# A change to a kernel

A Trainium2 kernel in raw Bass. Each change is traced through the code before it is run; then its result is given, and at the end why.

## The inputs

From the reference program:

~~~python
kernel_name = 'mk_adaln_d2_jaxref_r8_c07ac4'
~~~

The reference program's inputs, by name, type and shape:

~~~text
L0_attn_x: float32 [4, 512, 256]
L0_attn_w0: float32 [2, 128, 128]
L0_attn_w1: float32 [2, 128, 128]
L0_attn_w2: float32 [2, 128, 128]
L0_attn_W_qkv: float32 [256, 768]
L0_attn_W_lr: float32 [256, 6]
L0_attn_b_lr: float32 [6]
L0_attn_W_proj: float32 [256, 256]
L0_attn_onorm_w: float32 [128]
L0_ffn_SU_ug: float32 [256]
L0_ffn_SU_dp: float32 [1024]
L0_ffn_Wscale_ug: float32 [2048]
L0_ffn_Wscale_dp: float32 [256]
L0_ffn_W_up: float32 [1024, 256]
L0_ffn_W_gate: float32 [1024, 256]
L0_ffn_W_down: float32 [256, 1024]
L0_c: float32 [4, 256]
L0_wmod: float32 [256, 1536]
L1_attn_Wqkv: float32 [256, 3136]
L1_attn_Wk_up: float32 [64, 768]
L1_attn_Wv_up: float32 [64, 512]
L1_attn_Wo: float32 [2048, 256]
L1_ffn_switch_w: float32 [8, 65536]
L1_ffn_switch_b: float32 [8]
L1_ffn_w1: float32 [8, 16, 16]
L1_ffn_b1: float32 [8, 16]
L1_ffn_w2: float32 [8, 16, 16]
L1_ffn_b2: float32 [8, 16]
L1_ffn_w3: float32 [256, 256]
L1_ffn_b3: float32 [256]
L1_c: float32 [4, 256]
L1_wmod: float32 [256, 1536]
~~~

## The kernel

This version passes the check below. Parts that the changes do not touch are left out, as marked.

~~~python
from contextlib import ExitStack
import numpy as np
import concourse.bass as bass
from concourse import mybir
ALU = mybir.AluOpType
ACT = mybir.ActivationFunctionType
AX_X = mybir.AxisListType.X
F32 = mybir.dt.float32
BF16 = mybir.dt.bfloat16
P = 128
B, L, D = 4, 512, 256
KT = D // P
HD = 128
H = D // HD
C = 64
NCH = L // C
PAIRS = B // 2
NT = B * L // P
INTER = 1024
MT = INTER // P
LN_EPS = 1e-5
BASE_LR_INV = float(np.log(np.expm1(0.01)))
NH, NKV, LORA, ROPE, NOPE, DV = 16, 4, 64, 64, 128, 128
# ... lines 24 to 34 left out
SHIFT_A, SCALE_A, GATE_A, SHIFT_B, SCALE_B, GATE_B = range(6)
class Beside:
    def sync(self, sp):
        pass
    def tensor(self, pe, n):
        pass
    def scalar(self, act, n):
        pass
    def vector(self, dve, n):
        pass
    def gpsimd(self, pool):
        pass
class Chip:
# ... lines 48 to 65 stand in the diff
    k.ones = k.sbuf("ones", [P, P])
    k.mod = [k.sbuf(f"modT{l}", [P, 6 * KT, B]) for l in range(2)]
# ... lines 68 to 163 stand in the diff
    chunks = k.hT[:].rearrange("p k b l -> p k (b l)").rearrange("p k (t b c) -> p k t b c", t=NCH, b=B)
    with ExitStack() as scope:
        stats = k.sbuf(f"{name}_stats", [P, NT, 6], stack=scope)
        mv = k.sbuf(f"{name}_mv", [P, NT, 2], stack=scope)
        var = k.sbuf(f"{name}_var", [P, NT], stack=scope)
# ... lines 169 to 186 stand in the diff
                        dve.wait_ge(stats_done, NT * before + 4 * g + v + 1)
                        nc.vector.bn_aggr(mv[:, 4 * g + v, :], stats[:, 4 * g + v, :]).then_inc(mv_done, 1)
                    dve.wait_ge(mv_done, NT * before + 4 * g + 4)
                    nc.vector.tensor_scalar(var[:, 4 * g:4 * g + 4], mv[:, 4 * g:4 * g + 4, 1], LN_EPS, None, ALU.add)\
                        .then_inc(var_done, 1)
                sums(0)
                for g, tiles in enumerate(groups):
                    if g + 1 < 4:
                        sums(g + 1)
                    beside.vector(dve, g)
                    dve.wait_ge(rstd_done, 4 * before + g + 1)
                    if g >= 2:
                        dve.wait_ge(turned, 2 * 4 * before + 2 * (g - 1))
                    for v, n in enumerate(tiles):
                        nc.vector.tensor_scalar(xn[:, g % 2, v, :], x_tiles[n], mv[:, 4 * g + v, 0:1], rstd[:, 4 * g + v:4 * g + v + 1],
                                                ALU.subtract, ALU.mult).then_inc(xn_done, 1)
# ... lines 203 to 208 stand in the diff
                        .then_inc(rstd_done, 1)
                beside.gpsimd(pool)
            @block.tensor
# ... lines 212 to 217 stand in the diff
                            pe.wait_ge(taken, 2 * 4 * before + 2 * (g - 2) + kt + 1)
                        for v in range(4):
                            mm = nc.tensor.transpose(bank[2 * (g % 2) + kt][:, P * v:P * v + P],
                                                     xn[:, g % 2, v, P * kt:P * kt + P], k.eye[:])
                        mm.then_inc(turned, 1)
                beside.tensor(pe, 4)
            @block.scalar
            def _(act):
                for g in range(4):
                    beside.scalar(act, g)
                    for kt in range(KT):
                        act.wait_ge(turned, 2 * 4 * before + 2 * g + kt + 1)
# ... lines 230 to 236 stand in the diff
                                if by_chunks:
                                    to = chunks[:, kt, 4 * u:4 * u + 4, b, :]
                                else:
                                    to = k.hT[:, kt, b, 4 * C * u:4 * C * u + 4 * C].rearrange("p (v c) -> p v c", v=4)
                                op = nc.scalar.activation(
                                    to, v[:, :, j, :], ACT.Identity, scale=scale[:, s, b:b + 1], bias=shift[:, h, b:b + 1])
                        else:
                            op = nc.scalar.activation(k.hT[:, kt, g, :], src[:], ACT.Identity,
# ... lines 245 to 307 stand in the diff
    Q = 2 * 3
    W = U * HD
    PH = 10
    G, GT, A, AA, Y, YT, A1, AA1, X2, WN = range(PH)
    ca_b2 = NS_C * NS_A / (NS_B * NS_B)
    MQ = [3 * j + m for m in range(3) for j in range(2)]
# ... lines 314 to 325 stand in the diff
        qkv = sb("qkv", [P, PAIRS, 6, HD])
        sq = sb("qk_square", [P, PAIRS, 4, HD])
        ss_qk, n_qk, r_qk = (sb(n, [P, PAIRS * 4]) for n in ("ss_qk", "n_qk", "r_qk"))
        kl0, kl2, vl1 = (sb(n, [P, PAIRS, H, HD]) for n in ("k_lr0", "k_lr2", "v_lr1"))
        qT, qT_next = sb("qT", [P, PAIRS, H, P]), sb("qT_next", [P, PAIRS, H, P])
        kT, vT = sb("kT", [P, PAIRS, H, P]), sb("vT", [P, PAIRS, H, P])
        s_g, s_u, dgba, dhbm, hid, hb_s, t_1, d_g = (sb(n, [P, PAIRS, H, HD]) for n in (
# ... lines 333 to 335 left out
        w_sq = sb("w_sq", [P, Q, W])
        g_rows, w_rows = (sb(n, [P, Q * U]) for n in ("g_rows", "w_rows"))
        g_ss, g_norm, g_normp = (sb(n, [P, Q * U], BF16) for n in ("g_ss", "g_norm", "g_norm_eps"))
        g_r = sb("g_r", [P, Q * U])
        w_n, w_ne, w_i, w_f = (sb(n, [P, Q * U]) for n in ("w_n", "w_ne", "w_i", "w_f"))
        s_o, h_o = sb("out_sigmoid", [P, U * P]), sb("out_silu", [P, U * P])
        hid_o = sb("out_hidden", [P, PAIRS, H, P])
        o_sq = sb("o_sq", [P, W])
        o_ss, o_ms, o_rt, o_r = (sb(n, [P, U]) for n in ("o_ss", "o_ms", "o_root", "o_r"))
# ... lines 345 to 351 stand in the diff
                 "g_rooted", "g_step", "w_squared", "w_reduced", "w_rooted", "w_step", "w_scaled_dve", "w_scaled_pool",
                 "w_scaled_act", "out_summed", "out_sig", "out_silued", "out_hidden", "o_summed", "o_squared", "o_reduced",
                 "o_mean", "o_rooted", "o_inverted", "o_normed", "o_turned", "oT_taken", "proj_summed", "proj_gated_s", "x_added")
        s = {n: k.sem(f"fw_{n}") for n in names}
        made = [k.sem(f"matrices_made{q}") for q in range(Q)]
        taken = [k.sem(f"matrices_taken{q}") for q in range(Q)]
        scaler = {0: "w_scaled_dve", 1: "w_scaled_pool", 2: "w_scaled_act"}
        def bc(ap, n, f):
            return ap.unsqueeze(2).to_broadcast([P, n, f])
        def flat(x, q):
# ... lines 362 to 391 stand in the diff
                for i in range(PAIRS):
                    for kt in range(KT):
                        mm = nc.tensor.matmul(bank[4 + i][:], h_chunk[:, kt, P * i:P * i + P], w_qkv[:, kt, 0:2 * D],
                                              start=(kt == 0), stop=(kt == KT - 1))
                    mm.then_inc(s["qk_summed"], 1)
            def project_v(c):
# ... lines 398 to 401 left out
                mm.then_inc(s["v_summed"], 1)
# ... lines 403 to 413 left out
            def gates(t, first):
                pe.wait_ge(s["qk_taken"], PAIRS * (t + 1))
                pe.wait_ge(s["v_taken"], t + 1)
                if not first:
                    for q in range(Q):
                        pe.wait_ge(taken[q], PH * t)
# ... lines 420 to 475 left out
            def step(t, first=False, last=False):
                def mats(x, q):
                    return [x[:, q, HD * u:HD * u + HD] for u in range(U)]
                def begin(q, ph):
                    pe.wait_ge(taken[q], PH * t + ph)
                def turn(ph, src):
                    for q in range(Q):
                        begin(q, ph)
                        out = bank[q][:, 0:W // 2].bitcast(BF16)
                        for u in range(U):
                            mm = nc.tensor.transpose(out[:, HD * u:HD * u + HD], mats(src, q)[u], k.eye_bf[:])
                        mm.then_inc(made[q], 1)
# ... lines 488 to 499 left out
                if not last:
# ... lines 501 to 504 left out
                    pe.wait_ge(s["qk_acted"], PAIRS * (t + 2))
# ... lines 506 to 509 left out
                if not last:
                    pe.wait_ge(s["v_acted"], t + 2)
                pe.wait_ge(s["g_reduced"], Q * (t + 1))
                nc.tensor.matmul(bank[7][:, 0:Q * U], k.ones[:], g_rows[:], start=True, stop=True).then_inc(s["g_total"], 1)
# ... lines 514 to 556 left out
        def act_program(act):
# ... lines 558 to 589 left out
            def step(t, first=False, last=False):
                def take(ph, out, scale=1.0, half=False):
                    for q in (MQ if ph == G else range(Q)):
                        act.wait_ge(made[q], PH * t + ph + 1)
                        src = bank[q][:, 0:W // 2].bitcast(BF16) if half else bank[q][:]
# ... lines 595 to 654 left out
        def dve_program(dve):
            def copy_h(c):
                if isinstance(c, int):
                    src = tokens[:, :, B * C * c:B * C * c + B * C]
                else:
                    src = tokens[:, :, bass.ds(c * (B * C), B * C)]
                nc.vector.tensor_copy(h_chunk[:], src).then_inc(s["h_copied"], 1)
# ... lines 662 to 718 left out
                    nc.vector.tensor_tensor(s_u[:, i], gh[:, :, 0, :], s_g[:, i], ALU.mult).then_inc(s["silu_done"], 1)
# ... lines 720 to 728 left out
            def step(t, first=False, last=False):
                def scaled(ph, out, half):
                    for q in range(Q):
                        dve.wait_ge(made[q], PH * t + ph + 1)
                        src = bank[q][:, 0:W // 2].bitcast(BF16) if half else bank[q][:]
# ... lines 734 to 813 left out
        def pool_program(pool):
# ... lines 815 to 835 left out
            def step(t, first=False, last=False):
# ... lines 837 to 869 left out
        for half in range(2):
            for i in range(PAIRS):
                sp.dma_start(k.xb[C * half:C * half + C, 2 * i + j], k.x[C * j:C * j + C, half::2, i, :]).then_inc(k.x_moved, 16)
def stage_ffn(k):
    nc, I, bank = k.nc, k.ins, k.bank
    HALF = INTER // 2
# ... lines 876 to 878 left out
    with ExitStack() as scope:
        def sb(name, shape, dtype=F32):
            return k.sbuf(name, shape, dtype, stack=scope)
# ... lines 882 to 889 left out
        with ExitStack() as prep:
            raw, fly = (k.sbuf(n, [P, 2, KT, INTER], stack=prep) for n in ("ug_raw", "ug_butterfly"))
# ... lines 892 to 898 left out
                def sync(self, sp):
                    for dst, name in loads:
                        sp.dma_start(dst, I[name]).then_inc(f_in, 16)
                    move_to_rows(k, sp)
# ... lines 903 to 957 left out
        silu = sb("ffn_silu", [P, 2, L])
        act_t = sb("ffn_act", [P, MT, L])
        gated = sb("ffn_gated", [P, 2, 2, D])
        with nc.Block() as block:
            @block.sync
            def _(sp):
                sp.sem_inc(act_made, 2)
                sp.sem_inc(down_made, 1)
                sp.sem_inc(added, 1)
                for dst, name in k.attn_loads:
                    sp.dma_start(dst[:], I[name]).then_inc(k.attn_in, 16)
# ... lines 969 to 987 left out
            def _(act):
                with act.Fori(0, B) as b:
                    for m in range(MT):
                        act.wait_ge(ug_made, MT * b + m + 1)
                        nc.scalar.activation(silu[:, m % 2, :], bank[2 * (m % 2) + 1][:], ACT.Silu, scale=ws_gate[:, m:m + 1])\
                            .then_inc(silu_made, 1)
            @block.vector
            def _(dve):
                with dve.Fori(0, B) as b:
# ... lines 997 to 1004 left out
                    gate = k.gates[0][:, bass.ds(b, 1), :].to_broadcast([P, 2, D])
# ... lines 1006 to 1009 left out
            def _(pool):
                pool.wait_ge(k.x_moved, 16 * 8)
                with pool.Fori(0, B) as b:
                    for h in range(2):
                        pool.wait_ge(gated_made, 2 * b + h + 1)
                        tile = k.xb[:, bass.ds(b, 1), 2 * h:2 * h + 2, :].rearrange("p a q d -> p (a q) d")
                        nc.gpsimd.tensor_tensor(tile, tile, gated[:, h], ALU.add).then_inc(added, 1)
# ... lines 1017 to 1021 left out
def stage_attention(k):
    nc, I, bank = k.nc, k.ins, k.bank
# ... lines 1024 to 1027 left out
    with ExitStack() as scope:
        def sb(name, shape, dtype=F32):
            return k.sbuf(name, shape, dtype, stack=scope)
# ... lines 1031 to 1043 left out
            def sync(self, sp):
                for dst, name in loads:
                    sp.dma_start(dst[:], I[name]).then_inc(tables_in, 16)
# ... lines 1047 to 1065 left out
            def scalar(self, act, n):
                for m in shares[n]:
                    act.wait_ge(absorbed, m + 1)
                    if m < 4:
                        op = nc.scalar.activation(w_abs[:, m // 2, 4 * (m % 2):4 * (m % 2) + 4, :].rearrange("p a b -> p (a b)"),
                                                  bank[4 + m % 4][:], ACT.Copy, scale=QK_SCALE)
                    else:
                        op = nc.scalar.activation(w_vo[:, 2 * (m - 4):2 * (m - 4) + 2, :].rearrange("p a b -> p (a b)"),
                                                  bank[4 + m % 4][:], ACT.Copy)
                    op.then_inc(absorbed_taken, 1)
            def vector(self, dve, n):
                if n == 4:
                    dve.wait_ge(tables_in, 16 * len(loads))
                    nc.vector.tensor_copy(mask_bf[:], mask[:])
# ... lines 1080 to 1114 left out
        with nc.Block() as block:
            @block.tensor
            def _(pe):
# ... lines 1118 to 1134 left out
                def turn(b, u):
                    q = units[u][2]
                    pe.wait_ge(s["exped"], NU * b + u + 1)
                    for j in range(q + 1):
                        mm = nc.tensor.transpose(bank[5 + u % 2][:, P * j:P * j + P], probs[:, u % 3, P * j:P * j + P], k.eye[:])
                    mm.then_inc(s["turned"], 1)
# ... lines 1141 to 1217 left out
            def _(act):
# ... lines 1219 to 1222 left out
                def take_rows(b, p):
                    act.wait_ge(s["rows_turned"], NP * b + p + 1)
                    if p == 0 and not first(b):
                        act.wait_ge(s["proj_made"], 2 * b)
                    nc.scalar.activation(oT[:, p, :], bank[0][:], ACT.Copy).then_inc(s["oT_taken"], 1)
# ... lines 1228 to 1236 left out
                def units_of(b):
                    for st in range(NU + LW):
                        p, r = divmod(st, UN)
                        if st < NU:
# ... lines 1241 to 1243 left out
                            nc.scalar.activation(probs[:, st % 3, 0:n], score_bank[st % 3][:, 0:n], ACT.Exp,
                                                 bias=neg_max[:, st % 3:st % 3 + 1], accum_out=den[:, h, q:q + 1]).then_inc(s["exped"], 1)
# ... lines 1246 to 1252 left out
            def _(dve):
# ... lines 1254 to 1258 left out
                def rope_sin(j):
                    to = j ^ 1
# ... lines 1261 to 1309 left out
                def finish(b):
                    gate = k.gates[1][:, bass.ds(b, 1), :].to_broadcast([P, 2, D]) if not isinstance(b, int) \
# ... lines 1312 to 1320 left out
            def _(pool):
# ... lines 1322 to 1347 left out
def stage_experts(k):
    nc, I, bank = k.nc, k.ins, k.bank
    S = P // FH
    BE = B * E
    with ExitStack() as scope:
        def sb(name, shape, dtype=F32):
            return k.sbuf(name, shape, dtype, stack=scope)
# ... lines 1355 to 1361 left out
        before = sb("before", [P, E, E])
        scratch = sb("route_products", [P, KT, ROUTE])
        part = sb("route_parts", [P, BE])
# ... lines 1365 to 1380 left out
        e_in, step, summed, exped = (k.sem(f"moe_{n}") for n in ("in", "step", "route_summed", "route_exped"))
# ... lines 1382 to 1384 left out
        def spread(ap, shape, axis):
            return ap.unsqueeze(axis).to_broadcast(shape)
        ins = [(sw, "switch_w"), (sw_b, "switch_b"), (w12[0], "expert_w1"), (w12[1], "expert_w2"), (b12[0], "expert_b1"),
               (b12[1], "expert_b2"), (w3, "w3"), (b3, "b3"), (blocks, "blocks"), (before, "before")]
        sel = []
        with nc.Block() as block:
            @block.sync
            def _(sp):
                for dst, name in ins:
                    sp.dma_start(dst[:], I[name]).then_inc(e_in, 16)
            @block.vector
            def _(dve):
                n = [0]
                def done(op):
                    n[0] += 1
                    op.then_inc(step, 1)
                    dve.wait_ge(step, n[0])
# ... lines 1402 to 1435 left out
            def _(pe):
                pe.wait_ge(step, BE)
                nc.tensor.matmul(bank[0][:, 0:BE], k.ones[:], part[:], start=True, stop=True).then_inc(summed, 1)
            @block.scalar
            def _(act):
                act.wait_ge(step, BE + 3)
                nc.scalar.activation(prob[:], logit[:], ACT.Exp).then_inc(exped, 1)
            @block.gpsimd
            def _(pool):
                pool.wait_ge(e_in, 16 * len(ins))
                nc.gpsimd.tensor_tensor(xg[:], k.gates[2][:], spread(b3[:], [P, B, D], 1), ALU.mult).then_inc(b3_gated, 1)
                pool.wait_ge(b3_gated, 1)
                for b in range(B):
                    nc.gpsimd.tensor_tensor(k.xb[:, b], k.xb[:, b], spread(xg[:, b], [P, QT, D], 1), ALU.add).then_inc(x_ready, 1)
        items = [(b, kt) for b in range(B) for kt in range(KT)]
        with nc.Block() as block:
            @block.tensor
            def _(pe):
# ... lines 1454 to 1488 left out
            def _(act):
                for n, (b, kt) in enumerate(items):
                    for c in range(2):
                        act.wait_ge(up_made, 2 * n + c + 1)
                        if n >= 1:
                            act.wait_ge(down_made, n)
                        nc.scalar.activation(gel[:, c, :], bank[c][:], ACT.Gelu, bias=bias1[:, c, b:b + 1]).then_inc(gelu_done, 1)
            @block.vector
            def _(dve):
                def out(b):
                    for h in range(2):
                        dve.wait_ge(out_made, 2 * b + h + 1)
                        nc.vector.tensor_tensor(gated[:, b, 2 * h:2 * h + 2, :],
                                                bank[4 + 2 * (b % 2) + h][:].rearrange("p (q d) -> p q d", q=2),
                                                spread(k.gates[2][:, b], [P, 2, D], 1), ALU.mult).then_inc(out_gated, 1)
# ... lines 1504 to 1511 left out
            def _(pool):
                for b in range(B):
                    pool.wait_ge(out_gated, 2 * (b + 1))
                    nc.gpsimd.tensor_tensor(gated[:, b], gated[:, b], k.xb[:, b], ALU.add).then_inc(out_done, 1)
            @block.sync
            def _(sp):
                for b in range(B):
                    sp.wait_ge(out_done, b + 1)
                    sp.dma_start(k.out[b].rearrange("(q p) d -> p q d", p=P), gated[:, b]).then_inc(stored, 16)
                sp.wait_ge(stored, 16 * B)
def build(nc, ins, out):
# ... lines 1523 to 1532 stand in the diff
        stage_attention(k)
        stage_layernorm(k, "ln1b", k.row_tiles, 1, SHIFT_B, by_pairs=False)
        stage_experts(k)
def sylvester(n):
    h = np.ones((1, 1), np.float32)
    while len(h) < n:
        h = np.block([[h, h], [h, -h]])
    return h.astype(np.float32)
def rope_tables():
    inv = (1.0 / 10000.0 ** (np.arange(0, ROPE, 2, dtype=np.float32) / np.float32(ROPE))).astype(np.float32)
    angle = np.outer(np.tile(inv, 2), np.arange(L, dtype=np.float32)).astype(np.float32)
    sign = np.repeat(np.array([-1.0, 1.0], np.float32), ROPE // 2)[:, None]
# ... lines 1545 to 1552 left out
def lay_out(a):
    def rows(w):
        return w.reshape(-1, P, w.shape[1]).transpose(1, 0, 2)
    g = {n: np.asarray(v) for n, v in a.items()}
    ins = {}
# ... lines 1558 to 1602 left out
def kernel(**inputs):
# ... lines 1604 to 1607 left out
    ins = {n: nc.dram_tensor(f"in_{n}", v.shape, mybir.dt.from_np(v.dtype), kind="ExternalInput").ap() for n, v in arrays.items()}
# ... lines 1609 to 1612 left out
~~~

## The check

Each version is built for the chip and then run in the instruction-level simulator with its race detector on. The run must end, and the outputs must be finite and agree with the reference within bounds. A version can fail by a data race, a semaphore race, a deadlock, NaN or inf, wrong values, a read of memory that it has not written, or a refusal by the build. The simulator fills memory that was never written with NaN and refuses most reads of bytes that still belong to an earlier tile. The race detector takes semaphore waits and drains, with what follows from them, as order. Queue order serves between TensorE's matmuls and transposes, except in the row-tile case below; on another engine it does not order a compute instruction's write after an earlier compute instruction's read, whatever the distance. It also counts as data races, when nothing orders them, two engines on one PSUM bank and 32-partition quadrant, reads included; two matmuls from different row tiles of one tiling mode into one bank and quadrant; and two Pool instructions in which different Q7 cores both read or both write the same 16 partitions, the cores being counted from each operand's start partition. A wait on an engine's compute instruction covers its earlier compute instructions. Most reads of SBUF or PSUM bytes last written under another tensor's name are refused, padding included.

## Change 1, to the kernel above

~~~diff
--- before.py
+++ after.py
@@ -48,18 +48,18 @@
     def __init__(self, nc, stack, ins, out):
         self.nc, self.stack, self.ins, self.out = nc, stack, ins, out
         self.norms = 0
-        self.norm_sems = {}
+        self.shared_sems = {}
     def sbuf(self, name, shape, dtype=F32, stack=None):
         return (stack or self.stack).enter_context(self.nc.sbuf_tensor(name, shape, dtype))
-    def norm_sem(self, name):
-        if name not in self.norm_sems:
-            self.norm_sems[name] = self.sem(f"norm_{name}")
-        return self.norm_sems[name]
+    def shared_sem(self, name):
+        if name not in self.shared_sems:
+            self.shared_sems[name] = self.sem(name)
+        return self.shared_sems[name]
     def sem(self, name):
         return self.stack.enter_context(self.nc.semaphore(name))
-def stage_load_and_modulate(k):
-    nc, I = k.nc, k.ins
+def allocate_residents(k):
     k.x = k.sbuf("x_pairs", [P, NCH, PAIRS, D])
+    k.pair_tiles = [k.x[:, n // PAIRS, n % PAIRS, :] for n in range(NT)]
     k.hT = k.sbuf("hT", [P, KT, B, L])
     k.eye = k.sbuf("eye", [P, P])
     k.eye_bf = k.sbuf("eye_bf", [P, P], BF16)
@@ -68,96 +68,93 @@
     k.scale1 = [k.sbuf(f"scale1T{l}", [P, 6 * KT, B]) for l in range(2)]
     k.gate_pairs = k.sbuf("gate_pairs", [P, PAIRS, D])
     k.gates = [k.sbuf(f"gate{g}", [P, B, D]) for g in range(3)]
-    k.half = k.sbuf("half", [P, 32])
-    k.neg_half = k.sbuf("neg_half", [P, 32])
-    with ExitStack() as scope:
-        cT = [k.sbuf(f"cT{l}", [P, KT, B], stack=scope) for l in range(2)]
-        sc = [k.sbuf(f"silu_c{l}", [P, KT, B], stack=scope) for l in range(2)]
-        sc_pairs = k.sbuf("silu_c_pairs", [P, KT, B, C], stack=scope)
-        sc_rows = [k.sbuf(f"silu_c_rows{l}", [P, KT, B, P], stack=scope) for l in range(2)]
-        wmod = [k.sbuf(f"wmod{l}", [P, KT, 6 * D], stack=scope) for l in range(2)]
-        g_raw = k.sbuf("g_raw", [P, 3 * B + PAIRS, D], stack=scope)
-        g_sign = k.sbuf("g_sign", [P, 3 * B + PAIRS, D], stack=scope)
-        x_in, c_in, wmod_in, eye_in = (k.sem(n) for n in ("x_in", "c_in", "wmod_in", "eye_in"))
-        k.x_in = x_in
-        consts_set, silu_done, silu_spread = (k.sem(n) for n in ("consts_set", "silu_done", "silu_spread"))
-        mod_summed, mod_taken, gate_step = (k.sem(n) for n in ("mod_summed", "mod_taken", "gate_step"))
-        gate_summed = k.sem("gate_summed")
-        gate_taken = k.sem("gate_taken")
-        bank = k.bank
-        groups = [(0, GATE_A, None, PAIRS, 0)] + [(l, part, sc_rows[l], B, PAIRS + B * g) for g, (l, part) in
-                                                  enumerate(((0, GATE_B), (1, GATE_A), (1, GATE_B)))]
-        with nc.Block() as block:
-            @block.sync
-            def _(sp):
-                for l in range(2):
-                    sp.dma_start(cT[l][:], I[f"cT{l}"]).then_inc(c_in, 16)
-                for l in range(2):
-                    sp.dma_start(wmod[l][:], I[f"wmod{l}"]).then_inc(wmod_in, 16)
-                sp.dma_start(k.eye[:], I["eye"]).then_inc(eye_in, 16)
-                sp.dma_start(k.x[:], I["x"]).then_inc(x_in, 16)
-            @block.scalar
-            def _(act):
-                act.wait_ge(c_in, 32)
-                for l in range(2):
-                    nc.scalar.activation(sc[l][:], cT[l][:], ACT.Silu).then_inc(silu_done, 1)
-            @block.gpsimd
-            def _(pool):
-                nc.gpsimd.memset(k.ones[:], 1.0).then_inc(consts_set, 1)
-                nc.gpsimd.memset(k.half[:], 0.5).then_inc(consts_set, 1)
-                nc.gpsimd.memset(k.neg_half[:], -0.5).then_inc(consts_set, 1)
-            @block.vector
-            def _(dve):
-                dve.wait_ge(eye_in, 16)
-                nc.vector.tensor_copy(k.eye_bf[:], k.eye[:]).then_inc(consts_set, 1)
-                dve.wait_ge(silu_done, 2)
-                nc.vector.tensor_copy(sc_pairs[:], sc[0][:].unsqueeze(3).to_broadcast([P, KT, B, C])).then_inc(silu_spread, 1)
-                for l in range(2):
-                    nc.vector.tensor_copy(sc_rows[l][:], sc[l][:].unsqueeze(3).to_broadcast([P, KT, B, P])).then_inc(silu_spread, 1)
-                for l in range(2):
-                    dve.wait_ge(mod_summed, l + 1)
-                    src = bank[l][:, 0:6 * KT * B].rearrange("p (m b) -> p m b", b=B)
-                    nc.vector.tensor_copy(k.mod[l][:], src).then_inc(mod_taken, 1)
-                    nc.vector.tensor_scalar(k.scale1[l][:], src, 1.0, None, ALU.add).then_inc(mod_taken, 1)
-                row = 0
-                for g in range(7):
-                    dve.wait_ge(gate_summed, g + 1)
-                    nc.vector.tensor_copy(g_raw[:, row:row + 2, :], bank[(g + 2) % 8][:].rearrange("p (b d) -> p b d", d=D)).then_inc(gate_taken, 1)
-                    row += 2
-                dve.wait_ge(gate_taken, 7)
-                nc.vector.tensor_scalar(g_sign[:], g_raw[:], 0.0, 2.0, ALU.is_ge, ALU.mult).then_inc(gate_step, 1)
-                dve.wait_ge(gate_step, 1)
-                nc.vector.scalar_tensor_tensor(g_raw[:], g_raw[:], -1.0, g_raw[:], ALU.mult, ALU.max).then_inc(gate_step, 1)
-                dve.wait_ge(gate_step, 2)
-                nc.vector.tensor_scalar(g_raw[:], g_raw[:], 0.25, None, ALU.max).then_inc(gate_step, 1)
-                dve.wait_ge(gate_step, 3)
-                nc.vector.scalar_tensor_tensor(k.gate_pairs[:], g_sign[:, 0:PAIRS], -1.0, g_raw[:, 0:PAIRS], ALU.add, ALU.mult)
-                for g in range(3):
-                    r = slice(PAIRS + B * g, PAIRS + B * g + B)
-                    nc.vector.scalar_tensor_tensor(k.gates[g][:], g_sign[:, r], -1.0, g_raw[:, r], ALU.add, ALU.mult)
-            @block.tensor
-            def _(pe):
-                pe.wait_ge(silu_done, 2)
-                pe.wait_ge(wmod_in, 32)
-                for l in range(2):
-                    for m in range(6 * KT):
-                        for kt in range(KT):
-                            mm = nc.tensor.matmul(bank[l][:, B * m:B * m + B], wmod[l][:, kt, P * m:P * m + P],
-                                                  sc[l][:, kt, :], start=(kt == 0), stop=(kt == KT - 1))
-                    mm.then_inc(mod_summed, 1)
-                pe.wait_ge(silu_spread, 3)
-                g = 0
-                for l, part, rows, n, _ in groups:
-                    for b in range(n):
-                        if g == 6:
-                            pe.wait_ge(mod_taken, 2)
-                        for kt in range(KT):
-                            lhs = sc_pairs[:, kt, 2 * b:2 * b + 2, :].rearrange("p j c -> p (j c)") if rows is None else rows[:, kt, b, :]
-                            mm = nc.tensor.matmul(bank[(g + 2) % 8][:, D * (b % 2):D * (b % 2) + D], lhs,
-                                                  wmod[l][:, kt, D * part:D * part + D], start=(kt == 0), stop=(kt == KT - 1))
-                        if b % 2 == 1:
-                            mm.then_inc(gate_summed, 1)
-                            g += 1
+    k.neg_half = k.sbuf("neg_half", [P, 4])
+    k.eye_in, k.consts_set = k.sem("eye_in"), k.sem("consts_set")
+    k.x_in = [k.sem(f"x_in{h}") for h in range(2)]
+class Modulation:
+    def __init__(self, k, l, stack, onehot, onehot_pairs):
+        self.k, self.l, self.onehot, self.onehot_pairs = k, l, onehot, onehot_pairs
+        self.cT, self.silu = (k.sbuf(f"{n}{l}", [P, KT, B], stack=stack) for n in ("cT", "silu_c"))
+        self.w = k.sbuf(f"wmod{l}", [P, KT, 6 * D], stack=stack)
+        self.rows = k.sbuf(f"mod_rows{l}", [B, 6 * D], stack=stack)
+        self.sign, self.gate = (k.sbuf(f"{n}{l}", [B, 2, D], stack=stack) for n in ("gate_sign", "gate_rows"))
+        self.w_in = k.sem(f"mod{l}_w_in")
+        self.c_in, self.silu_done, self.rows_made, self.rows_taken, self.turned, self.mod_taken, self.step, self.spread_made, \
+            self.spread_taken = (k.shared_sem(f"mod_{n}") for n in (
+                "c_in", "silu_done", "rows_made", "rows_taken", "turned", "mod_taken", "step", "spread_made", "spread_taken"))
+    def load_c(self, sp):
+        sp.dma_start(self.cT[:], self.k.ins[f"cT{self.l}"]).then_inc(self.c_in, 16)
+    def load_w(self, sp):
+        sp.dma_start(self.w[:], self.k.ins[f"wmod{self.l}"]).then_inc(self.w_in, 16)
+    def take_silu(self, act):
+        act.wait_ge(self.c_in, 32)
+        self.k.nc.scalar.activation(self.silu[:], self.cT[:], ACT.Silu).then_inc(self.silu_done, 1)
+    def make_rows(self, pe):
+        pe.wait_ge(self.silu_done, self.l + 1)
+        pe.wait_ge(self.w_in, 16)
+        for n in range(3):
+            for kt in range(KT):
+                mm = self.k.nc.tensor.matmul(self.k.bank[4 + n][0:B, :], self.silu[:, kt, :], self.w[:, kt, 2 * D * n:2 * D * n + 2 * D],
+                                             start=(kt == 0), stop=(kt == KT - 1))
+            mm.then_inc(self.rows_made, 1)
+    def take_rows(self, act):
+        for n in range(3):
+            act.wait_ge(self.rows_made, 3 * self.l + n + 1)
+            self.k.nc.scalar.activation(self.rows[:, 2 * D * n:2 * D * n + 2 * D], self.k.bank[4 + n][0:B, :], ACT.Copy)\
+                .then_inc(self.rows_taken, 1)
+    def turn(self, pe):
+        pe.wait_ge(self.rows_taken, 3 * self.l + 3)
+        for part in (SHIFT_A, SCALE_A, SHIFT_B, SCALE_B):
+            for m in range(KT * part, KT * part + KT):
+                mm = self.k.nc.tensor.transpose(self.k.bank[7][:, B * m:B * m + B], self.rows[:, P * m:P * m + P], self.k.eye[0:B, 0:B])
+        mm.then_inc(self.turned, 1)
+    def take_mod(self, dve):
+        def parts(x):
+            return x.rearrange("p (a m b) -> p a m b", a=2, b=B)[:, :, 0:2 * KT, :]
+        dve.wait_ge(self.turned, self.l + 1)
+        src = parts(self.k.bank[7][:, 0:6 * KT * B])
+        self.k.nc.vector.tensor_copy(parts(self.k.mod[self.l][:].rearrange("p m b -> p (m b)")), src).then_inc(self.mod_taken, 1)
+        self.k.nc.vector.tensor_scalar(parts(self.k.scale1[self.l][:].rearrange("p m b -> p (m b)")), src, 1.0, None, ALU.add)\
+            .then_inc(self.mod_taken, 1)
+    def guard_gates(self, dve):
+        v, step, gate, sign = self.k.nc.vector, self.step, self.gate[:], self.sign[:]
+        raw = self.rows[:].rearrange("b (a m d) -> b a m d", a=2, d=D)[:, :, GATE_A, :]
+        dve.wait_ge(self.rows_taken, 3 * self.l + 3)
+        v.tensor_scalar(sign, raw, 0.0, 2.0, ALU.is_ge, ALU.mult).then_inc(step, 1)
+        v.scalar_tensor_tensor(gate, raw, -1.0, raw, ALU.mult, ALU.max).then_inc(step, 1)
+        dve.wait_ge(step, 4 * self.l + 2)
+        v.tensor_scalar(gate, gate, 0.25, None, ALU.max).then_inc(step, 1)
+        dve.wait_ge(step, 4 * self.l + 3)
+        v.scalar_tensor_tensor(gate, sign, -1.0, gate, ALU.add, ALU.mult).then_inc(step, 1)
+    def spread(self, pe):
+        k, bank = self.k, self.k.bank
+        pe.wait_ge(self.step, 4 * self.l + 4)
+        pe.wait_ge(self.rows_taken, 3 * self.l + 3)
+        pe.wait_ge(self.mod_taken, 2 * self.l + 2)
+        if self.l == 0:
+            for i in range(PAIRS):
+                mm = k.nc.tensor.matmul(bank[4][:, D * i:D * i + D], self.onehot_pairs[:, i, :], self.gate[:, 0, :], start=True, stop=True)
+            mm.then_inc(self.spread_made, 1)
+            for b in range(B):
+                mm = k.nc.tensor.matmul(bank[5 + b // 2][:, D * (b % 2):D * (b % 2) + D], self.onehot[:, b, :], self.gate[:, 1, :],
+                                        start=True, stop=True)
+                if b % 2 == 1:
+                    mm.then_inc(self.spread_made, 1)
+        else:
+            for b in range(B):
+                k.nc.tensor.matmul(bank[4 + b][:], self.onehot[:, b, :], self.gate[:].rearrange("b a d -> b (a d)"),
+                                   start=True, stop=True).then_inc(self.spread_made, 1)
+    def take_gates(self, act):
+        k, copy = self.k, self.k.nc.scalar.activation
+        for n in range(3 if self.l == 0 else B):
+            act.wait_ge(self.spread_made, 3 * self.l + n + 1)
+            src = k.bank[4 + n][:].rearrange("p (a d) -> p a d", a=2)
+            if self.l == 0:
+                op = copy(k.gate_pairs[:] if n == 0 else k.gates[0][:, 2 * (n - 1):2 * (n - 1) + 2, :], src, ACT.Copy)
+            else:
+                copy(k.gates[1][:, n, :], src[:, 0, :], ACT.Copy)
+                op = copy(k.gates[2][:, n, :], src[:, 1, :], ACT.Copy)
+            op.then_inc(self.spread_taken, 1)
 def stage_layernorm(k, name, x_tiles, layer, part, by_pairs, by_chunks=False, beside=Beside()):
     nc, bank = k.nc, k.bank
     shift, scale = k.mod[layer], k.scale1[layer]
@@ -169,18 +166,18 @@
         rstd = k.sbuf(f"{name}_rstd", [P, NT], stack=scope)
         xn = k.sbuf(f"{name}_xn", [P, 2, 4, D], stack=scope)
         stats_done, mv_done, var_done, rstd_done, xn_done, turned, taken = (
-            k.norm_sem(s) for s in ("stats_done", "mv_done", "var_done", "rstd_done", "xn_done", "turned", "taken"))
+            k.shared_sem(f"norm_{s}") for s in ("stats_done", "mv_done", "var_done", "rstd_done", "xn_done", "turned", "taken"))
         before = k.norms
         k.norms += 1
-        groups = [[(4 * u + v) * PAIRS + i for v in range(4)] for i in range(PAIRS) for u in range(2)] if by_pairs \
+        groups = [[(4 * u + v) * PAIRS + i for v in range(4)] for u in range(2) for i in range(PAIRS)] if by_pairs \
             else [[4 * b + v for v in range(4)] for b in range(B)]
         with nc.Block() as block:
             block.sync(beside.sync)
             @block.vector
             def _(dve):
-                if layer == 0 and part == SHIFT_A:
-                    dve.wait_ge(k.x_in, 16)
                 def sums(g):
+                    if by_chunks and g % 2 == 0:
+                        dve.wait_ge(k.x_in[g // 2], 16)
                     for v, n in enumerate(groups[g]):
                         nc.vector.bn_stats(stats[:, 4 * g + v, :], x_tiles[n]).then_inc(stats_done, 1)
                     for v in range(4):
@@ -203,6 +200,10 @@
                 beside.vector(dve, 4)
             @block.gpsimd
             def _(pool):
+                if by_chunks:
+                    nc.gpsimd.memset(k.neg_half[:], -0.5).then_inc(k.consts_set, 1)
+                    nc.gpsimd.memset(k.ones[:], 1.0).then_inc(k.consts_set, 1)
+                    pool.wait_ge(k.consts_set, 1)
                 for g in range(4):
                     pool.wait_ge(var_done, 4 * before + g + 1)
                     nc.gpsimd.tensor_tensor(rstd[:, 4 * g:4 * g + 4], var[:, 4 * g:4 * g + 4], k.neg_half[:, 0:4], ALU.pow)\
@@ -212,6 +213,8 @@
             def _(pe):
                 for g in range(4):
                     beside.tensor(pe, g)
+                    if by_chunks and g == 0:
+                        pe.wait_ge(k.eye_in, 16)
                     pe.wait_ge(xn_done, NT * before + 4 * g + 4)
                     for kt in range(KT):
                         if g >= 2:
@@ -230,7 +233,7 @@
                         src = bank[2 * (g % 2) + kt]
                         s, h = KT * (part + 1) + kt, KT * part + kt
                         if by_pairs:
-                            i, u = divmod(g, 2)
+                            u, i = divmod(g, 2)
                             v = src[:].rearrange("p (v j c) -> p v j c", v=4, j=2)
                             for j in range(2):
                                 b = 2 * i + j
@@ -245,63 +248,57 @@
                                                       scale=scale[:, s, g:g + 1], bias=shift[:, h, g:g + 1])
                         op.then_inc(taken, 1)
                 beside.scalar(act, 4)
-def stage_learning_rates(k):
-    nc, I, bank = k.nc, k.ins, k.bank
+class LearningRates:
     R = 3 * H
-    k.lr = k.sbuf("lr", [P, NCH, PAIRS, R])
-    with ExitStack() as scope:
-        w = k.sbuf("w_lr", [P, KT, R], stack=scope)
-        bias = k.sbuf("b_lr", [P, R], stack=scope)
-        z, u, v, m = (k.sbuf(f"lr_{n}", [P, NT * R], stack=scope) for n in "zuvm")
-        lr_in, z_summed, step, lr_act = (k.sem(n) for n in ("lr_in", "z_summed", "lr_step", "lr_act"))
-        tokens = k.hT[:].rearrange("p k b l -> p k (b l)")
-        k_lr = k.lr[:].rearrange("p t i r -> p (t i r)")
-        with nc.Block() as block:
-            @block.sync
-            def _(sp):
-                sp.dma_start(w[:], I["w_lr"]).then_inc(lr_in, 16)
-                sp.dma_start(bias[:], I["b_lr"]).then_inc(lr_in, 16)
-            @block.tensor
-            def _(pe):
-                pe.wait_ge(lr_in, 32)
-                for t in range(NCH):
-                    for i in range(PAIRS):
-                        n = t * PAIRS + i
-                        for kt in range(KT):
-                            mm = nc.tensor.matmul(bank[0][:, R * n:R * n + R], tokens[:, kt, P * n:P * n + P],
-                                                  w[:, kt, :], start=(kt == 0), stop=(kt == KT - 1))
-                mm.then_inc(z_summed, 1)
-            @block.vector
-            def _(dve):
-                dve.wait_ge(lr_in, 32)
-                dve.wait_ge(z_summed, 1)
-                n = [0]
-                def done(op):
-                    n[0] += 1
-                    op.then_inc(step, 1)
-                    dve.wait_ge(step, n[0])
-                done(nc.vector.scalar_tensor_tensor(
-                    z[:].rearrange("p (n r) -> p n r", r=R), bank[0][:, 0:NT * R].rearrange("p (n r) -> p n r", r=R),
-                    BASE_LR_INV, bias[:].unsqueeze(1).to_broadcast([P, NT, R]), ALU.add, ALU.add))
-                done(nc.vector.scalar_tensor_tensor(u[:], z[:], -1.0, z[:], ALU.mult, ALU.min))
-                dve.wait_ge(lr_act, 1)
-                done(nc.vector.tensor_scalar(m[:], v[:], 1.0, None, ALU.add))
-                dve.wait_ge(lr_act, 2)
-                done(nc.vector.tensor_scalar(m[:], m[:], -1.0, None, ALU.add))
-                done(nc.vector.tensor_tensor(u[:], u[:], v[:], ALU.mult))
-                done(nc.vector.tensor_scalar(k_lr, m[:], 0.0, None, ALU.is_equal))
-                done(nc.vector.tensor_tensor(v[:], v[:], k_lr, ALU.mult))
-                done(nc.vector.tensor_scalar(m[:], m[:], 1e-30, None, ALU.max))
-                done(nc.vector.reciprocal(m[:], m[:]))
-                done(nc.vector.tensor_tensor(u[:], u[:], m[:], ALU.mult))
-                done(nc.vector.tensor_tensor(u[:], u[:], v[:], ALU.add))
-                done(nc.vector.scalar_tensor_tensor(k_lr, z[:], 0.0, u[:], ALU.max, ALU.add))
-            @block.scalar
-            def _(act):
-                act.wait_ge(step, 2)
-                nc.scalar.activation(v[:], u[:], ACT.Exp).then_inc(lr_act, 1)
-                act.wait_ge(step, 3)
-                nc.scalar.activation(u[:], m[:], ACT.Ln).then_inc(lr_act, 1)
+    def __init__(self, k, stack):
+        self.k = k
+        self.w = k.sbuf("w_lr", [P, KT, self.R], stack=stack)
+        self.bias = k.sbuf("b_lr", [P, self.R], stack=stack)
+        self.z, self.u, self.v, self.m = (k.sbuf(f"lr_{n}", [P, NT * self.R], stack=stack) for n in "zuvm")
+        self.lr_in, self.z_summed, self.step, self.lr_act = (k.sem(n) for n in ("lr_in", "z_summed", "lr_step", "lr_act"))
+    def load(self, sp):
+        sp.dma_start(self.w[:], self.k.ins["w_lr"]).then_inc(self.lr_in, 16)
+        sp.dma_start(self.bias[:], self.k.ins["b_lr"]).then_inc(self.lr_in, 16)
+    def project(self, pe):
+        R, tokens = self.R, self.k.hT[:].rearrange("p k b l -> p k (b l)")
+        pe.wait_ge(self.lr_in, 32)
+        for n in range(NT):
+            for kt in range(KT):
+                mm = self.k.nc.tensor.matmul(self.k.bank[0][:, R * n:R * n + R], tokens[:, kt, P * n:P * n + P],
+                                             self.w[:, kt, :], start=(kt == 0), stop=(kt == KT - 1))
+        mm.then_inc(self.z_summed, 1)
+    def exponentials(self, act):
+        act.wait_ge(self.step, 2)
+        self.k.nc.scalar.activation(self.v[:], self.u[:], ACT.Exp).then_inc(self.lr_act, 1)
+        act.wait_ge(self.step, 3)
+        self.k.nc.scalar.activation(self.u[:], self.m[:], ACT.Ln).then_inc(self.lr_act, 1)
+    def softplus(self, dve):
+        nc, R, step = self.k.nc, self.R, self.step
+        z, u, v, m = (x[:] for x in (self.z, self.u, self.v, self.m))
+        k_lr = self.k.lr[:].rearrange("p t i r -> p (t i r)")
+        dve.wait_ge(self.lr_in, 32)
+        dve.wait_ge(self.z_summed, 1)
+        n = [0]
+        def done(op):
+            n[0] += 1
+            op.then_inc(step, 1)
+            dve.wait_ge(step, n[0])
+        done(nc.vector.scalar_tensor_tensor(
+            z.rearrange("p (n r) -> p n r", r=R), self.k.bank[0][:, 0:NT * R].rearrange("p (n r) -> p n r", r=R),
+            BASE_LR_INV, self.bias[:].unsqueeze(1).to_broadcast([P, NT, R]), ALU.add, ALU.add))
+        done(nc.vector.scalar_tensor_tensor(u, z, -1.0, z, ALU.mult, ALU.min))
+        dve.wait_ge(self.lr_act, 1)
+        done(nc.vector.tensor_scalar(m, v, 1.0, None, ALU.add))
+        dve.wait_ge(self.lr_act, 2)
+        done(nc.vector.tensor_scalar(m, m, -1.0, None, ALU.add))
+        done(nc.vector.tensor_tensor(u, u, v, ALU.mult))
+        done(nc.vector.tensor_scalar(k_lr, m, 0.0, None, ALU.is_equal))
+        done(nc.vector.tensor_tensor(v, v, k_lr, ALU.mult))
+        done(nc.vector.tensor_scalar(m, m, 1e-30, None, ALU.max))
+        done(nc.vector.reciprocal(m, m))
+        done(nc.vector.tensor_tensor(u, u, m, ALU.mult))
+        done(nc.vector.tensor_tensor(u, u, v, ALU.add))
+        done(nc.vector.scalar_tensor_tensor(k_lr, z, 0.0, u, ALU.max, ALU.add))
 def stage_fast_weights(k):
     nc, I, bank = k.nc, k.ins, k.bank
     U = PAIRS * H
@@ -314,12 +311,97 @@
     with ExitStack() as scope:
         def sb(name, shape, dtype=F32):
             return k.sbuf(name, shape, dtype, stack=scope)
+        k.lr = sb("lr", [P, NCH, PAIRS, 3 * H])
         w_qkv = sb("w_qkv", [P, KT, 3 * D])
         w_proj = sb("w_proj", [P, H, D])
         onorm = sb("onorm", [P, 1])
         state = sb("state", [P, Q, U, HD])
         weight = sb("weight", [P, Q, U, HD])
         wnorm = sb("wnorm", [P, Q * U])
+        with ExitStack() as start:
+            onehot = k.sbuf("onehot", [B, B, P], stack=start)
+            onehot_pairs = k.sbuf("onehot_pairs", [B, PAIRS, P], stack=start)
+            mods = [Modulation(k, l, start, onehot, onehot_pairs) for l in range(2)]
+            rates = LearningRates(k, start)
+            n0_sq, n0_rows, n0 = (k.sbuf(n, sh, stack=start) for n, sh in (
+                ("start_square", [P, 3, H, HD]), ("start_sums", [P, 3 * H]), ("start_norms", [P, 3 * H])))
+            w_in, proj_in, onehot_set, start_step = (k.sem(n) for n in ("fw_state_in", "fw_proj_in", "onehot_set", "fw_start_step"))
+            N_STATE = 2 * PAIRS * 2
+            class Start(Beside):
+                def sync(self, sp):
+                    for m in mods:
+                        m.load_c(sp)
+                    sp.dma_start(k.eye[:], I["eye"]).then_inc(k.eye_in, 16)
+                    mods[0].load_w(sp)
+                    for h in range(2):
+                        half = slice(NCH // 2 * h, NCH // 2 * h + NCH // 2)
+                        sp.dma_start(k.x[:, half], I["x"][:, half]).then_inc(k.x_in[h], 16)
+                    rates.load(sp)
+                    mods[1].load_w(sp)
+                    for i in range(PAIRS):
+                        for j in range(2):
+                            sp.dma_start(state[:, 3 * j:3 * j + 3, H * i:H * i + H, :], I["state0"]).then_inc(w_in, 16)
+                            sp.dma_start(weight[:, 3 * j:3 * j + 3, H * i:H * i + H, :], I["weight0"]).then_inc(w_in, 16)
+                    sp.dma_start(w_proj[:], I["w_proj"]).then_inc(proj_in, 16)
+                    sp.dma_start(onorm[:], I["onorm"]).then_inc(proj_in, 16)
+                    sp.dma_start(w_qkv[:], I["w_qkv"]).then_inc(proj_in, 16)
+                def tensor(self, pe, n):
+                    if n == 0:
+                        mods[0].make_rows(pe)
+                        pe.wait_ge(k.eye_in, 16)
+                        mods[0].turn(pe)
+                    if n == 1:
+                        pe.wait_ge(onehot_set, 2)
+                        mods[0].spread(pe)
+                    if n == 2:
+                        pe.wait_ge(mods[0].spread_taken, 3)
+                        mods[1].make_rows(pe)
+                    if n == 3:
+                        mods[1].turn(pe)
+                    if n == 4:
+                        pe.wait_ge(k.shared_sem("norm_taken"), 2 * 4)
+                        rates.project(pe)
+                        mods[1].spread(pe)
+                def scalar(self, act, n):
+                    if n == 0:
+                        for m in mods:
+                            m.take_silu(act)
+                        mods[0].take_rows(act)
+                        act.wait_ge(mods[0].mod_taken, 2)
+                    if n == 1:
+                        mods[0].take_gates(act)
+                    if n == 3:
+                        mods[1].take_rows(act)
+                    if n == 4:
+                        act.wait_ge(start_step, 2)
+                        nc.scalar.activation(n0[:], n0_rows[:], ACT.Sqrt).then_inc(start_step, 1)
+                        rates.exponentials(act)
+                        mods[1].take_gates(act)
+                def vector(self, dve, n):
+                    if n == 0:
+                        dve.wait_ge(k.eye_in, 16)
+                        nc.vector.tensor_copy(k.eye_bf[:], k.eye[:])
+                        nc.vector.tensor_copy(onehot[:], k.eye[0:B, 0:B].unsqueeze(2).to_broadcast([B, B, P])).then_inc(onehot_set, 1)
+                        nc.vector.tensor_copy(onehot_pairs[:].rearrange("b i (j c) -> b (i j) c", j=2),
+                                              k.eye[0:B, 0:B].unsqueeze(2).to_broadcast([B, B, C])).then_inc(onehot_set, 1)
+                        mods[0].guard_gates(dve)
+                        mods[0].take_mod(dve)
+                    if n == 3:
+                        mods[1].guard_gates(dve)
+                    if n == 4:
+                        mods[1].take_mod(dve)
+                        dve.wait_ge(w_in, 16 * N_STATE)
+                        nc.vector.tensor_tensor(n0_sq[:], state[:, 0:3, 0:H, :], state[:, 0:3, 0:H, :], ALU.mult).then_inc(start_step, 1)
+                        dve.wait_ge(start_step, 1)
+                        nc.vector.tensor_reduce(n0_rows[:], n0_sq[:].rearrange("p m h d -> p (m h) d"), AX_X, ALU.add).then_inc(start_step, 1)
+                        rates.softplus(dve)
+                        dve.wait_ge(start_step, 3)
+                        for j in range(2):
+                            to = wnorm[:, 3 * U * j:3 * U * j + 3 * U].rearrange("p (m i h) -> p m i h", m=3, i=PAIRS)
+                            nc.vector.tensor_copy(to, n0[:].rearrange("p (m h) -> p m h", m=3).unsqueeze(2).to_broadcast([P, 3, PAIRS, H]))
+                        dve.wait_ge(proj_in, 48)
+                        nc.vector.tensor_scalar(w_proj[:], w_proj[:], onorm[:], None, ALU.mult)
+            stage_layernorm(k, "ln0a", k.pair_tiles, 0, SHIFT_A, by_pairs=True, by_chunks=True, beside=Start())
         h_chunk = sb("h_chunk", [P, KT, B * C])
         tokens = k.hT[:].rearrange("p k b l -> p k (b l)")
         sig = sb("qkv_sigmoid", [P, PAIRS, 3 * D])
@@ -345,7 +427,7 @@
         o_n = sb("o_n", [P, PAIRS, H, HD])
         oT = sb("oT", [P, PAIRS, H, P])
         add = sb("proj_gated", [P, PAIRS, D])
-        names = ("w_in", "w_set", "w_rooted0", "h_copied", "qk_summed", "v_summed", "qk_sig", "v_sig", "qk_acted", "v_acted",
+        names = ("h_copied", "qk_summed", "v_summed", "qk_sig", "v_sig", "qk_acted", "v_acted",
                  "qk_squared", "qk_reduced", "qk_rooted", "qk_step", "qk_normed", "lr_applied", "qk_turned", "v_turned",
                  "qk_taken", "v_taken", "q_moved", "gates_summed", "gate_acted", "silu_done", "slope_part", "slope_done",
                  "hidden_done", "dh_used", "grads_ready", "g_squared_dve", "g_squared_pool", "g_reduced", "g_total", "g_copied",
@@ -362,30 +444,6 @@
             return x[:, q].rearrange("p u d -> p (u d)")
         def mat3(ap):
             return ap.rearrange("p (u d) -> p u d", u=U)
-        with nc.Block() as block:
-            @block.sync
-            def _(sp):
-                sp.dma_start(w_qkv[:], I["w_qkv"]).then_inc(s["w_in"], 16)
-                for i in range(PAIRS):
-                    for j in range(2):
-                        for m in range(3):
-                            sp.dma_start(state[:, 3 * j + m, H * i:H * i + H, :], I["state0"][:, m]).then_inc(s["w_in"], 16)
-                            sp.dma_start(weight[:, 3 * j + m, H * i:H * i + H, :], I["weight0"][:, m]).then_inc(s["w_in"], 16)
-                sp.dma_start(w_proj[:], I["w_proj"]).then_inc(s["w_in"], 16)
-                sp.dma_start(onorm[:], I["onorm"]).then_inc(s["w_in"], 16)
-            @block.vector
-            def _(dve):
-                dve.wait_ge(s["w_in"], 16 * 27)
-                for q in range(Q):
-                    nc.vector.tensor_tensor(w_sq[:, q, :], flat(state, q), flat(state, q), ALU.mult).then_inc(s["w_set"], 1)
-                for q in range(Q):
-                    dve.wait_ge(s["w_set"], q + 1)
-                    nc.vector.tensor_reduce(w_rows[:, U * q:U * q + U], mat3(w_sq[:, q]), AX_X, ALU.add).then_inc(s["w_set"], 1)
-                nc.vector.tensor_scalar(w_proj[:], w_proj[:], onorm[:], None, ALU.mult)
-            @block.scalar
-            def _(act):
-                act.wait_ge(s["w_set"], 2 * Q)
-                nc.scalar.activation(wnorm[:], w_rows[:], ACT.Sqrt)
         def pe_program(pe):
             def project_qk(c):
                 pe.wait_ge(s["h_copied"], c + 1)
@@ -1523,10 +1581,7 @@
     with ExitStack() as stack:
         k = Chip(nc, stack, ins, out)
         k.bank = [stack.enter_context(nc.psum_tensor(f"bank{i}", [P, 512], F32)) for i in range(8)]
-        stage_load_and_modulate(k)
-        k.pair_tiles = [k.x[:, n // PAIRS, n % PAIRS, :] for n in range(NT)]
-        stage_layernorm(k, "ln0a", k.pair_tiles, 0, SHIFT_A, by_pairs=True, by_chunks=True)
-        stage_learning_rates(k)
+        allocate_residents(k)
         stage_fast_weights(k)
         stage_ffn(k)
         k.row_tiles = [k.xb[:, n // QT, n % QT, :] for n in range(NT)]
~~~

### Trace

1. The hunks in order:
 - `norm_sem` becomes `shared_sem`. Loading becomes `allocate_residents`, with `neg_half` [P,4], no `half`, and `x_in` as two semaphores.
 - `Modulation` is new: rows in banks 4 to 6, turns in bank 7, spreads in banks 4 to 7, and nine shared semaphores.
 - Layernorm reorders its groups, waits on x by halves, memsets constants on Pool, and waits on `eye_in`.
 - `LearningRates` becomes a class on bank 0.
 - `Start` runs beside ln0a, and `k.lr` moves into the fast-weights scope.
 - Three semaphore names and the old initial block go. `build` loses three stages.

2. Group order. `for u in range(2) for i in range(PAIRS)` gives g = 2u+i, and ScalarE now uses `u, i = divmod(g, 2)`. For g=1: u=0, i=1, tiles 1,3,5,7, batches 2 and 3. For g=3: tiles 9 to 15 odd. Chunks 4u..4u+3 lie in DMA half u, and `sums` waits `x_in[g // 2]` at g=0 and g=2. Groups 1 and 3 follow on the same queue behind those waits. Each `x_in` has one DMA of 16. Consistent.

3. Do the engines deadlock?
 - PE: rows0, turn0, norm g0, spread0, g1, rows1, g2, turn1, g3, project, spread1.
 - ScalarE: silus, take_rows0, wait `mod_taken` 2, g0, take_gates0, g1, g2, take_rows1, g3, Sqrt, exponentials, take_gates1.
 - VectorE: sums 0 and 1, guard0, take_mod0, xn g0, sums 2, xn g1, sums 3, xn g2, guard1, xn g3, take_mod1, norms, softplus.
 - turn0 needs `rows_taken` 3, and take_rows0 needs only rows0. take_mod0 needs turn0, which precedes PE's wait on `xn_done` 4.
 - PE's rows1 waits `spread_taken` 3, given by ScalarE before its g1. PE has already issued g1, so ScalarE moves on.
 - take_rows1 follows ScalarE g2, which needs PE g2, which needs xn g2; VectorE issues that before guard1's wait on `rows_taken` 6. turn1 needs 6 as well, and no cycle appears.
 - At the end `norm_taken` 8 comes from ScalarE g3 (4 groups × 2). Softplus needs `z_summed`, and ScalarE needs `start_step` 2, issued before softplus. The chain runs through.

4. Semaphore counts. `c_in` is waited at 32 with two DMAs. State: `N_STATE` = 8, and the loops issue 2×2×2 = 8 DMAs. `proj_in` 48 covers three and `lr_in` 32 covers two. `spread_made` reaches 3, then 7, with waits 1..3 and 4..7. `step` reaches 4, then 8. `start_step`: VectorE 1 and 2, ScalarE 3 after its wait for 2. Could a layer-1 increment satisfy a layer-0 wait? Layer-1 rows start only after PE has waited `spread_taken` 3, behind spread0's waits on `step` 4 and `mod_taken` 2. Shared counters are each incremented by one engine in order, and `c_in` is waited in full.

5. PSUM.
 - Norm uses banks 0 to 3. rows0 writes `bank[4 + n][0:B, :]` while ScalarE reads bank 4+n only after `rows_made` n+1, so a later matmul is in another bank.
 - spread0 rewrites banks 4 to 6 after `rows_taken` 3. rows1 rewrites them after `spread_taken` 3.
 - turn1 rewrites bank 7, and PE already waited `mod_taken` 2 in spread0, covering both VectorE reads.
 - spread1 writes banks 4 to 7 after `rows_taken` 6 and `mod_taken` 4.
 - Project writes bank 0 after `norm_taken` 8, so ScalarE's last read of banks 2 and 3 is also past.
 The Trainium skill's warning covers two open accumulation groups in one bank and quadrant. Spread matmuls are single with start and stop set, and rows finish both kt before moving bank, so no cleared bit costs a partial sum.

6. Row tiles. The 4-row matmuls and transposes start at partition 0, as do the 128-row ones, so no different row tile of one mode appears. Reuse of banks 4 to 6 between sizes also passes through semaphores.

7. Modulation values. `turn` fills parts 0, 1, 3, 4; `parts` splits 12 m-columns as 2×6 and takes the first four of each, so exactly parts 0,1 and 3,4. Unwritten gate columns of bank 7 are not read. `raw` takes part 2 of each half: parts 2 and 5, GATE_A and GATE_B. The pair one-hot gives partition 64j+c of pair i batch 2i+j, and `gates[0]` comes from banks 5 and 6, two batches each. Destinations equal the old groups: layer-0 A to pairs, layer-0 B, layer-1 A, layer-1 B.

8. Read after write on VectorE in `guard_gates`. The first two operations read `raw` and write separate buffers. The third waits `step` 4l+2 before rewriting `gate`; the fourth waits 4l+3. PE waits 4l+4. The DRAIN hazard that the Trainium skill warns of is met by semaphores.

9. Softplus and exponentials. ScalarE's Ln writes `u`, which its Exp read. Exp's `lr_act` 1 is waited by VectorE before `step` 3, and ScalarE waits `step` 3. That write after read is ordered.

10. Initial norms. n0 is sqrt of the sum over d of state squared for (m, h), copied to index 12j+4m+2i+h. That equals q·U+u for q=3j+m, u=2i+h. VectorE waits `start_step` 3. Every (j, i) copy of state is the same DRAM data, so one norm serves.

11. Constants. Pool sets `neg_half` first, then `ones`, and waits `consts_set` 1 before the first pow, so the first memset is done. Pow reads columns 0:4 of [P,4]. `ones` and `eye_bf` have no printed reader inside this block. Printed readers of `ones` stand in later blocks. Whether left-out lines use `k.half` or wider `neg_half` is not printed.

12. Freed memory. All DMAs into `start` tensors are waited (cT, both weights, rates), and later tensors such as `h_chunk` are written by their own copies first. The nested scope closes last-in first-out. Start adds about 24 KiB weights, 12 rows, 8 gates and a few small ones, before `h_chunk` and the buffers after it exist.

13. Weighing: no fault follows from the printed lines. The riskiest access is turn1 and spread1 overwriting bank 7 that VectorE reads; `pe.wait_ge(self.mod_taken, 2 * self.l + 2)` closes it for each layer. Left-out readers of narrowed constants remain the residual risk. The forecast is that the version passes.

Verdict before the run: it passes the check (chance of passing: 84 in 100).

### Result

The version passed the check.

## Why change 1 passed

A near version failed with a semaphore race:

~~~text
SemaphoreRace: DVE (I-75) waits for semaphore $101 x_in >= 16, which can be met by SP (I-56) (incremented it to 16) and also by SP (I-57) (incremented it to 32): on hardware the wait may pass after either.
~~~

From that version to this one:

~~~diff
--- before.py
+++ after.py
@@ -70,5 +70,6 @@
     k.gates = [k.sbuf(f"gate{g}", [P, B, D]) for g in range(3)]
     k.neg_half = k.sbuf("neg_half", [P, 4])
-    k.eye_in, k.x_in, k.consts_set = k.sem("eye_in"), k.sem("x_in"), k.sem("consts_set")
+    k.eye_in, k.consts_set = k.sem("eye_in"), k.sem("consts_set")
+    k.x_in = [k.sem(f"x_in{h}") for h in range(2)]
 class Modulation:
     def __init__(self, k, l, stack, onehot, onehot_pairs):
@@ -177,5 +178,5 @@
                 def sums(g):
                     if by_chunks and g % 2 == 0:
-                        dve.wait_ge(k.x_in, 16 * (g // 2 + 1))
+                        dve.wait_ge(k.x_in[g // 2], 16)
                     for v, n in enumerate(groups[g]):
                         nc.vector.bn_stats(stats[:, 4 * g + v, :], x_tiles[n]).then_inc(stats_done, 1)
@@ -335,5 +336,5 @@
                     for h in range(2):
                         half = slice(NCH // 2 * h, NCH // 2 * h + NCH // 2)
-                        sp.dma_start(k.x[:, half], I["x"][:, half]).then_inc(k.x_in, 16)
+                        sp.dma_start(k.x[:, half], I["x"][:, half]).then_inc(k.x_in[h], 16)
                     rates.load(sp)
                     mods[1].load_w(sp)
~~~

The change splits the load of x into two DMAs on one queue, so that `sums(0)` can start on the first half. VectorE must know which half has landed. In this version each half has its own semaphore, `k.x_in = [k.sem(f"x_in{h}") for h in range(2)]`, and the wait is `dve.wait_ge(k.x_in[g // 2], 16)`. Only one DMA adds to each, so 16 can mean only that half.

The near version used one `x_in` and waited `16 * (g // 2 + 1)`. Its first wait, for 16, is the one the message names: SP (I-56) takes the count to 16 and SP (I-57) to 32, and on hardware the wait may pass after either.

The deciding rule is in the message and agrees with the Trainium skill's DMA page: the engines of a DMA finish independently and each adds 1, so two DMAs in flight on one semaphore can reach 16 before the first has fully landed. `sums(0)` could then read stale x; that outcome on a chip was not run.

The change's other semaphores that collect several DMAs are waited for at their full sum: `c_in` at 32, `lr_in` at 32, `w_in` at `16 * N_STATE`, `proj_in` at 48. A full sum names no single DMA and needs none.

The trace in hindsight. The forecast was right. Step 2 decided it: "Each `x_in` has one DMA of 16", with groups 1 and 3 queued behind the waits at g=0 and g=2. Step 4 recounts correctly as well: 2 DMAs for `c_in`, 8 for the state, 3 for `proj_in`, 2 for `lr_in`, each waited for in full. The last step named the bank 7 overwrite as the riskiest access; the near version's run shows that the x load was a place that did break. Step 11 rested on left-out lines about `k.half` and the narrowed `neg_half`; the pass settles that doubt for the simulator.

To carry over. When one load is split into several DMAs and a consumer waits for the first part alone, check that each part has its own semaphore, or that each later part's increment is ordered after that wait or after the first part's increment; while the DMAs are in flight together, a shared one is sound only where the wait asks for the sum of all increments.
